# Earlier first load of the second layer's weight tile with separate arrival semaphores, and reordered bank evacuation and row statistics in the attention loop

A Trainium2 kernel in raw Bass, reviewed for correctness before it was run.

## The reference

~~~python
import numpy as np
import jax
import jax.numpy as jnp
def _softmax(x, axis=-1):
    return jax.nn.softmax(x, axis=axis)
def _gelu(x):
    return jax.nn.gelu(x, approximate=True)
def _silu(x):
    return jax.nn.silu(x)
def _sigmoid(x):
    return jax.nn.sigmoid(x)
def _layernorm(x, axis=-1, eps=1e-05):
    m = jnp.mean(x, axis=axis, keepdims=True)
    v = jnp.var(x, axis=axis, keepdims=True)
    return (x - m) / jnp.sqrt(v + eps)
def _scatter_add(tgt, idx, src, axis=0):
    return tgt.at[idx].add(src)
def _segment_sum(src, seg, n):
    return jax.ops.segment_sum(src, seg, n)
kernel_name = 'mk_gnn_resnorm_d2_gnn_r8_21c742'
def setup_inputs(seed: int=0):
    np.random.seed(seed)
    _w = jnp.asarray
    def _rec_inputs():
        import jax
        import jax.numpy as jnp
        _gk = jax.random.key(seed)
        x = -0.0003019 + 1 * jax.random.normal(jax.random.fold_in(_gk, 1), (2500, 1024), jnp.float32)
        src = jax.random.randint(jax.random.fold_in(_gk, 2), (80000,), 0, 2500, jnp.int32)
        dst = jnp.minimum((2500 * jax.random.uniform(jax.random.fold_in(_gk, 3), (80000,)) ** 2.0).astype(jnp.int32), 19999)
        _o = jnp.argsort(dst, stable=True)
        src = src[_o]
        dst = dst[_o]
        edge_weight = jax.random.uniform(jax.random.fold_in(_gk, 12), (80000,), jnp.float32, 0.0, 0.999998)
        return (x, src, dst, edge_weight)
    x, src, dst, edge_weight = _rec_inputs()
    def _L0_gnn_setup():
        import jax, jax.numpy as jnp
        import numpy as np
        N, IN_FEAT, OUT_FEAT, HEADS, E = (2500, 1024, 256, 4, 40000)
        NEG_SLOPE = 0.2
        key = jax.random.key(seed)
        k1, k2, k3, k4, k5, k6 = jax.random.split(key, 6)
        h = jax.random.normal(k1, (N, IN_FEAT), dtype=jnp.float32)
        src = jax.random.randint(k2, (E,), 0, N, dtype=jnp.int32)
        dst = jax.random.randint(k3, (E,), 0, N, dtype=jnp.int32)
        W = jax.random.normal(k4, (HEADS, IN_FEAT, OUT_FEAT), dtype=jnp.float32) * (1.0 / np.sqrt(IN_FEAT))
        a_l = jax.random.normal(k5, (HEADS, OUT_FEAT), dtype=jnp.float32) * (1.0 / np.sqrt(OUT_FEAT))
        a_r = jax.random.normal(k6, (HEADS, OUT_FEAT), dtype=jnp.float32) * (1.0 / np.sqrt(OUT_FEAT))
        return {'h': h, 'W': W, 'a_l': a_l, 'a_r': a_r, 'src': src, 'dst': dst}
    _L0_gnn_all = _L0_gnn_setup()
    _L0_gnn_in = {k: v for k, v in _L0_gnn_all.items() if k in ('W', 'a_l', 'a_r')}
    del _L0_gnn_all
    def _L1_gnn_setup():
        import jax, jax.numpy as jnp
        import numpy as np
        N_NODES = 2500
        N_EDGES = 40000
        F_IN = 1024
        F_OUT = 1024
        key = jax.random.key(seed)
        k1, k2, k3, k4, k5 = jax.random.split(key, 5)
        x = jax.random.normal(k1, (N_NODES, F_IN), dtype=jnp.float32)
        std = 1.0 / np.sqrt(F_OUT)
        W = jax.random.uniform(k2, (F_IN, F_OUT), minval=-std, maxval=std, dtype=jnp.float32)
        edge_w = jax.random.uniform(k3, (N_EDGES,), dtype=jnp.float32)
        src = jax.random.randint(k4, (N_EDGES,), 0, N_NODES, dtype=jnp.int32)
        dst = jax.random.randint(k5, (N_EDGES,), 0, N_NODES, dtype=jnp.int32)
        return {'x': x, 'W': W, 'edge_w': edge_w, 'src': src, 'dst': dst}
    _L1_gnn_all = _L1_gnn_setup()
    _L1_gnn_in = {k: v for k, v in _L1_gnn_all.items() if k in ('W',)}
    del _L1_gnn_all
    return {'x': x, 'src': src, 'dst': dst, 'edge_weight': edge_weight, 'L0_gnn_W': _L0_gnn_in['W'], 'L0_gnn_a_l': _L0_gnn_in['a_l'], 'L0_gnn_a_r': _L0_gnn_in['a_r'], 'L1_gnn_W': _L1_gnn_in['W']}
def reference(x, src, dst, edge_weight, L0_gnn_W, L0_gnn_a_l, L0_gnn_a_r, L1_gnn_W):
    import jax
    import jax.numpy as jnp
    def _L0_gnn_ref(h, W, a_l, a_r, src, dst):
        import jax, jax.numpy as jnp
        import numpy as np
        N, IN_FEAT, OUT_FEAT, HEADS, E = (2500, 1024, 256, 4, 40000)
        NEG_SLOPE = 0.2
        z = jnp.einsum('ni,hif->nhf', h, W)
        el = jnp.einsum('nhf,hf->nh', z, a_l)
        er = jnp.einsum('nhf,hf->nh', z, a_r)
        e = jax.nn.leaky_relu(el[src] + er[dst], NEG_SLOPE)
        m = jax.ops.segment_max(e, dst, num_segments=N)
        ex = jnp.exp(e - m[dst])
        s = jax.ops.segment_sum(ex, dst, num_segments=N)
        alpha = ex / s[dst]
        out = jax.ops.segment_sum(alpha[:, :, None] * z[src], dst, num_segments=N)
        return out.reshape(N, HEADS * OUT_FEAT)
    def _L1_gnn_ref(x, W, edge_w, src, dst):
        import jax, jax.numpy as jnp
        import numpy as np
        N_NODES = 2500
        N_EDGES = 40000
        F_IN = 1024
        F_OUT = 1024
        support = jnp.matmul(x, W)
        messages = support[src] * edge_w[:, None]
        out = jax.ops.segment_sum(messages, dst, num_segments=N_NODES)
        return out
    x = _layernorm(x + _L0_gnn_ref(x, L0_gnn_W, L0_gnn_a_l, L0_gnn_a_r, src, dst), axis=-1)
    x = _layernorm(x + _L1_gnn_ref(x, L1_gnn_W, edge_weight, src, dst), axis=-1)
    return x
_drawn_inputs = setup_inputs
def setup_inputs(seed=0):
    import zlib
    import numpy as np
    out = dict(_drawn_inputs(seed))
    spreads = {}
    factors = {}
    for name, (base, spread) in spreads.items():
        noise = np.random.default_rng([zlib.crc32(name.encode()), seed]).standard_normal(out[name].shape)
        drawn = base * np.exp(spread * noise) if base else spread * noise
        out[name] = jnp.asarray(drawn.astype(out[name].dtype))
    for name, factor in factors.items():
        out[name] = (out[name] * factor).astype(out[name].dtype)
    return out
~~~

## The kernel before

This version passed the check below.

Parts that the change does not touch are left out, as marked.

~~~python
import concourse.bass as bass
from concourse import mybir
from contextlib import ExitStack
def gat_gcn_resnorm(nc, x, src, dst, edge_weight, W0, a_l, a_r, W1, out):
    f32, f32r = mybir.dt.float32, mybir.dt.float32r
    bf16, f16, i32 = mybir.dt.bfloat16, mybir.dt.float16, mybir.dt.int32
    ALU, ACT, AX = mybir.AluOpType, mybir.ActivationFunctionType, mybir.AxisListType
    N, F = x.shape
    H, _, FH = W0.shape
    E = src.shape[0]
    T = 125
    NT = N // T
    KF = F // 128
    HALF = F // 2
    FA = FH + 1
    C = E // 128
    CB = C // T
    WD = 25
    WC = WD * NT
    WT = T // WD
    NW = N // WD
    SUBS = (13, 12)
    NS = len(SUBS)
    SUB0 = [sum(SUBS[:k]) for k in range(NS)]
    NB = 2 * NS * WT
    BATCH = 4
    PAIR = 2
    NP = 2
    CPAD = C + NP * PAIR - 1
    PARTS = 3
    R = PARTS * H
    BIG = 1.0e30
    ROUND = 12582912.0
    SLOPE = 0.2
    EPS = 1e-5
    ROUNDS_MAX = NW * NS * C
    PER_TILE = WT * NS
    SHARES = [1] * (PER_TILE - 1) + [NT - PER_TILE + 1]
    SHARE = [(sum(SHARES[:n]), sum(SHARES[:n + 1])) for n in range(PER_TILE)]
    POOL_FROM = 2
    AHEAD = 2
    PEAKS_TURN = NT - 6
    LOGITS_TURN = NT - AHEAD - 1
    assert sum(SHARES) == NT and N == NT * T and E == C * 128 and C == CB * T and NW <= 128 and WC <= 512 and sum(SUBS) == WD
    w2_dram = nc.dram_tensor("w2_dram", (NT, T, NT * T), f32, kind="Internal").ap()
    xraw_dram = nc.dram_tensor("xraw_dram", (NT, T, F), f32, kind="Internal").ap()
    range_dram = nc.dram_tensor("range_dram", (NW, 2 * NS), i32, kind="Internal").ap()
    x_t = x.rearrange("(t p) f -> t p f", p=T)
    out_t = out.rearrange("(t p) f -> t p f", p=T)
    def tile_of(dram, t):
        return dram[bass.ds(t, 1)].rearrange("o p f -> (o p) f")
    ctx = ExitStack()
    with ctx:
        def sem(name):
            return ctx.enter_context(nc.semaphore(name))
        SIZE = {f32: 4, f32r: 4, i32: 4, bf16: 2, f16: 2}
        BASE = (nc.sbuf_base + 31) // 32 * 32
        LIMIT = nc.sbuf_top - BASE
        class Region:
            def __init__(self, at):
                self.at = at
            def __call__(self, name, shape, dt=f32):
# ... lines 63 to 67 left out
                self.at += n
                assert self.at <= LIMIT, (name, self.at)
                return t
        every = Region(0)
        ident = every("ident", [128, 128])
        ident_b = every("ident_b", [128, 128], bf16)
# ... lines 74 to 77 left out
        spread = every("spread", [128, 3])
        l0 = Region(every.at)
        key = l0("key", [128, CPAD])
        low = l0("low", [128, CPAD])
# ... lines 82 to 85 left out
        rng = l0("rng", [128, 8])
        rng_i = l0("rng_i", [128, 2 * NS], i32)
        elr = l0("elr", [128, NT, 2 * H])
        part_f = l0("part_f", [128, NT, 2, H])
# ... lines 90 to 93 left out
        after_z = l0.at
        prodp = Region(after_z)
        w_hi = prodp("w_hi", [128, KF, F], f32r)
        w_lo = prodp("w_lo", [128, KF, F], f32r)
# ... lines 98 to 104 left out
        prod = prodp("prod", [T, F])
        prep = Region(after_z - 4 * NT * H * FA)
        raw_i = prep("raw_i", [T, 2, CB, 128], i32)
        whi_r = prep("parts_b", [T, CB, 128], bf16)
        edge = prep("edge", [T, 9, CB, 128])
        w_raw = prep("w_raw", [128, KF, F])
        assert prep.at <= after_z
        prep1 = Region(after_z + 4 * KF * F)
        diag = prep1("diag", [T, 2 * CB, T])
        ones = prep1("ones", [128, 128])
        iota_i = prep1("iota_i", [128, C], i32)
        lane_i = prep1("lane_i", [128, 1], i32)
        agg = Region(after_z)
        count = agg("count", [T, 2, NT, T])
        wsum = agg("wsum", [T, NT, T])
# ... lines 120 to 136 left out
        xsum = agg("xsum", [T, F])
        l1 = Region(every.at)
        assert agg.at <= prodp.at - 4 * 3 * F
        sup_hi, sup_lo = [], []
        for n in range(2):
            sup_hi.append(l1(f"sup_hi{n}", [T, NT, HALF], f32r))
            second_lo = l1.at
            sup_lo.append(l1(f"sup_lo{n}", [T, NT, HALF], f32r))
        after_sup = l1.at
        l1p = Region(after_sup)
        w1_hi = l1p("w1_hi", [128, KF, HALF], f32r)
        w1_lo = l1p("w1_lo", [128, KF, HALF], f32r)
        yT_hi = [l1p(f"yT_hi{b}", [128, KF, T], f32r) for b in range(2)]
        yT_lo = [l1p(f"yT_lo{b}", [128, KF, T], f32r) for b in range(2)]
        early = Region((LIMIT - 4 * (KF * HALF + 2 * F)) // 32 * 32)
        assert agg.at <= early.at
        w1_raw = [early("w1_raw0", [128, KF, HALF]), Region(second_lo)("w1_raw1", [128, KF, HALF])]
        assert l1p.at <= early.at
        yt = [early(f"yt{b}", [T, F]) for b in range(2)]
        l1a = Region(after_sup)
        w2_raw = [l1a(f"w2_raw{b}", [T, NT, T]) for b in range(2)]
        NG = 4
        GS = NT // NG
        w2_hi = [l1a(f"w2_hi{g}", [T, GS, T], f32r) for g in range(NG)]
        w2_lo = [l1a(f"w2_lo{g}", [T, GS, T], f32r) for g in range(NG)]
        yres = [l1a(f"yres{b}", [T, F]) for b in range(2)]
        ysum = l1a("ysum", [T, F])
        ynew = l1a("ynew", [T, F])
        ps = ctx.enter_context(nc.psum_tensor("ps", [128, 8, 512], f32))
        COUNT, WSUM, SCORE = 4, 5, 6
        EL_BANKS = (0, 1, 2, 3, SCORE)
        assert 2 * NT == 8 * len(EL_BANKS)
        def bf_view(bank):
            return ps[:, bank, :].bitcast(bf16)
        names = """edges_in weights_in attn_in const_made const_self range_out range_in
            edge_made edge_turned edge_kept diag_made range_spread w_hi_made w_lo_made elr_made
            x0_in x1_in turned xT_hi_made xT_lo_made product z_kept z_kept_act elc_made el_turned lrow_made
            batch_s_made batch_made batch_w_act batch_w_pool batch_used pair_s_made pair_made pair_w_act pair_w_pool pair_used bank_kept absent_made reach_made peak_part wsum_free w2_out
            peak_made peak_turned top_made q_made q_turned qrow_made scores exp_done emax_done prob_done
            agg_done agg_kept res_in res_free xsum_made xsum_out xsum_free chain chain_pool
            rstd_var rstd_std w1_in0 w1_in1 w1_hi_made w1_split
            y0_in y1_in y_norm y_turned yT_hi_made yT_lo_made y_product sup_hi_made sup_lo_made
            w2_in0 w2_in1 w2_hi_made w2_lo_made group_used l1_agg l1_agg_kept l1_var l1_std l1_made l1_out
            l1_free""".split()
        S = {n: sem(n) for n in names}
        block = ctx.enter_context(nc.Block())
        def load_bounds(eng, regs, tile):
            eng.load(regs, ranges[0:1, bass.ds(NB * tile, NB)])
        def first_of(eng, regs, n):
            return eng.snap(regs[2 * n], min_val=0, max_val=C - BATCH)
        def end_of(eng, regs, n):
            return eng.snap(regs[2 * n + 1], min_val=0, max_val=C)
        @block.sync
        def _(sp):
            sp.dma_start(raw_i[:, 0], src.rearrange("(b r k) -> r b k", b=CB, r=T)).then_inc(S["edges_in"], 16)
            sp.dma_start(raw_i[:, 1], dst.rearrange("(b r k) -> r b k", b=CB, r=T)).then_inc(S["edges_in"], 16)
            sp.dma_start(edge[:, 0], edge_weight.rearrange("(b r k) -> r b k", b=CB, r=T)).then_inc(S["edges_in"], 16)
            for b, arrived in enumerate((S["x0_in"], S["x1_in"])):
# ... lines 195 to 200 left out
            with sp.Fori(1, NT // 2) as i:
                for b, arrived in enumerate((S["x0_in"], S["x1_in"])):
                    sp.wait_ge(S["turned"], 2 * i + b - 1)
                    sp.dma_start(xt[b][:, :], tile_of(x_t, 2 * i + b)).then_inc(arrived, 16)
            sp.wait_ge(S["range_out"], 1)
            sp.dma_start(range_dram, rng_i[0:NW, :]).then_inc(S["range_in"], 16)
# ... lines 207 to 214 left out
            def weights_out(t):
                sp.wait_ge(S["bank_kept"], WT * t + WT + 1)
                sp.dma_start(tile_of(w2_dram, t), wsum.rearrange("p s d -> p (s d)")).then_inc(S["w2_out"], 16)
                sp.wait_ge(S["w2_out"], 16 * t + 16)
                sp.sem_inc(S["wsum_free"], 1)
            def rows_in_out(t):
                sp.wait_ge(S["xsum_made"], t + 1)
                sp.dma_start(tile_of(xraw_dram, t), xsum[:, :]).then_inc(S["xsum_out"], 16)
                sp.wait_ge(S["xsum_out"], 16 * t + 16)
                sp.sem_inc(S["xsum_free"], 1)
            def residual_in(t):
                sp.wait_ge(S["res_free"], t + 1)
                sp.dma_start(xres[:, :], tile_of(x_t, t)).then_inc(S["res_in"], 16)
            sp.sem_inc(S["wsum_free"], 1)
            sp.sem_inc(S["xsum_free"], 1)
# ... lines 230 to 232 left out
                weights_out(t + 1)
                rows_in_out(t)
            residual_in(NT - 1)
            for b, arrived in enumerate((S["y0_in"], S["y1_in"])):
                sp.dma_start(yt[b][:, :], tile_of(xraw_dram, b)).then_inc(arrived, 16)
            rows_in_out(NT - 1)
            sp.wait_ge(S["rstd_var"], 1)
            sp.wait_ge(S["xsum_free"], NT + 1)
            for n in range(2):
                if n:
                    w1_half_in(1)
                with sp.Fori(1 - n, NT // 2) as i:
                    for b, arrived in enumerate((S["y0_in"], S["y1_in"])):
                        sp.wait_ge(S["y_turned"], NT * n + 2 * i + b + 1)
                        sp.dma_start(yt[b][:, :], tile_of(xraw_dram, 2 * i + b)).then_inc(arrived, 16)
            sp.wait_ge(S["sup_lo_made"], 2 * NT)
            sp.wait_ge(S["sup_hi_made"], 2 * NT)
            arrived1 = (S["w2_in0"], S["w2_in1"])
            def tile_in(t, b):
                sp.dma_start(w2_raw[b].rearrange("p s d -> p (s d)"), tile_of(w2_dram, t)).then_inc(arrived1[b], 16)
                sp.dma_start(yres[b][:, :], tile_of(xraw_dram, t)).then_inc(arrived1[b], 16)
            def tile_out(t):
                sp.wait_ge(S["l1_made"], t + 1)
                sp.dma_start(tile_of(out_t, t), ynew[:, :]).then_inc(S["l1_out"], 16)
                sp.wait_ge(S["l1_out"], 16 * t + 16)
                sp.sem_inc(S["l1_free"], 1)
            sp.sem_inc(S["l1_free"], 1)
            for b in range(2):
                tile_in(b, b)
            with sp.Fori(0, NT // 2 - 1) as i:
                for b in range(2):
                    sp.wait_ge(S["l1_agg_kept"], 2 * i + b + 3)
                    tile_in(2 * i + b + 2, b)
                    tile_out(2 * i + b)
            for b in range(2):
                tile_out(NT - 2 + b)
            sp.wait_ge(S["l1_out"], 16 * NT)
        @block.gpsimd
        def _(pool):
            n = [0]
            def link(ins):
                n[0] += 1
                ins.then_inc(S["const_self"], 1)
                pool.wait_ge(S["const_self"], n[0])
            link(pool.iota(iota_i[:], pattern=[[1, C]], base=0, channel_multiplier=0))
            link(pool.iota(lane_i[:], pattern=[[0, 1]], base=0, channel_multiplier=1))
            link(pool.tensor_copy(iota_f[:], iota_i[:]))
            link(pool.tensor_copy(iota[:], iota_i[:, 0:WC]))
# ... lines 281 to 319 left out
            def batch(n):
                pool.wait_ge(S["batch_s_made"], pool.snap(batches, min_val=0, max_val=NW * NS) + 1)
                pool.reg_add(batches, batches, 1)
                weigh(batch_hots[n % 2], first_of(pool, regs, n), BATCH, S["batch_w_pool"])
# ... lines 324 to 340 left out
            def windows(a):
                for n in range(PER_TILE):
                    rest(n)
                    if n + 1 < PER_TILE:
                        batch(n + 1)
                    else:
                        load_bounds(pool, regs, a + 1)
                        batch(0)
                    if n >= NS:
                        reaches(a, n // NS - 1, n % NS)
                for half in range(2):
                    reaches(a, WT - 1, half)
            def softmax_rows(a):
# ... lines 354 to 378 left out
                for j in range(PARTS):
                    part = qc[:, :, j * H:(j + 1) * H]
                    link_a(pool.tensor_copy(part, q[:, :, :]))
                    if j < PARTS - 1:
                        link_a(pool.tensor_tensor(q[:, :, :], q[:, :, :], part, ALU.subtract))
                assert m[0] == POOL_LINKS, m[0]
                pool.sem_inc(S["q_made"], 1)
            POOL_LINKS = 15
# ... lines 387 to 404 left out
        def _(pe):
# ... lines 406 to 463 left out
            def part_of_window(a, n):
                if n % NS == 0:
                    pe.wait_ge(S["bank_kept"], WT * a + n // NS + 1)
                count_chunks(batch_hots[n % 2], BATCH, n % NS, PER_TILE * a + n + 1,
                             ("batch_made", "batch_w_act", "batch_w_pool", "batch_used"), True)
# ... lines 469 to 492 left out
            def attend(t, s):
# ... lines 494 to 499 left out
                last.then_inc(S["agg_done"], 1)
            def tile(t, counting):
                for n, (s0, s1) in enumerate(SHARE):
                    if counting:
                        part_of_window(t + 1, n)
                    for s in range(s0, s1):
                        if s + AHEAD < NT:
                            scores(t, s + AHEAD)
                        elif counting:
                            if s + AHEAD == NT:
                                pe.wait_ge(S["qrow_made"], t + 2)
                            scores(t + 1, s + AHEAD - NT)
                        if counting and s == PEAKS_TURN:
                            turn_peaks(t + 1)
                        if counting and s == LOGITS_TURN:
                            turn_logits(t + 1)
                        attend(t, s)
            load_bounds(pe, regs, 0)
            for n in range(PER_TILE):
                part_of_window(0, n)
                if n == 3:
# ... lines 521 to 531 left out
            with pe.Fori(0, NT - 1) as t:
                load_bounds(pe, regs, t + 1)
                tile(t, True)
            tile(NT - 1, False)
            pe.wait_ge(S["agg_kept"], H * NT + H)
            ys = (S["y0_in"], S["y1_in"])
            pe.sem_inc(S["y_turned"], 2)
            for n in range(2):
                pe.wait_ge(S["y_norm"], NT * n + 1)
                turn(pe, yt, ys, 16 * (NT // 2) * n + 16, 0, 0, S["y_turned"])
                def features1(i, final):
                    for b in range(2):
                        t = 2 * i + b
                        pe.wait_ge(S["yT_lo_made"], NT * n + t + 1)
                        if not (final and b):
                            pe.wait_ge(S["y_norm"], NT * n + t + 2)
                            turn(pe, yt, ys, 16 * (NT // 2) * n + 16 * i + 16 + 16 * b, t + 1, 1 - b, S["y_turned"])
                        for k in range(KF):
                            last = three_products(pe, ps[0:T, 2 + b, :], yT_hi[b][:, k, :], yT_lo[b][:, k, :],
                                                  w1_hi[:, k, :], w1_lo[:, k, :], k == 0, k == KF - 1)
                        last.then_inc(S["y_product"], 1)
                with pe.Fori(0, NT // 2 - 1) as i:
                    features1(i, False)
                features1(NT // 2 - 1, True)
            pe.wait_ge(S["sup_lo_made"], 2 * NT)
            pe.sem_inc(S["group_used"], NG)
            with pe.Fori(0, NT // 2) as i:
                for b in range(2):
                    t = 2 * i + b
                    pe.wait_ge(S["l1_agg_kept"], t + 1)
                    for g in range(NG):
                        pe.wait_ge(S["w2_lo_made"], NG * t + g + 1)
                        for s in range(GS):
                            for n in range(2):
                                last = three_products(pe, ps[0:T, 2 * b + n, :], w2_hi[g][:, s, :], w2_lo[g][:, s, :],
                                                      sup_hi[n][:, GS * g + s, :], sup_lo[n][:, GS * g + s, :],
                                                      g == 0 and s == 0, g == NG - 1 and s == GS - 1)
                        last.then_inc(S["group_used"], 1)
        @block.scalar
        def _(act):
# ... lines 572 to 579 left out
            def features(i, final):
                for b in range(2):
                    t = 2 * i + b
                    if not (final and b):
                        turned_hi(S["turned"], t + 2, xT_hi[1 - b], S["xT_hi_made"])
                    act.wait_ge(S["product"], t + 1)
                    act.activation(z[:, bass.ds(t, 1), H // 2:, 0:FH].rearrange("p o h f -> p (o h) f"),
                                   ps[0:T, 3 + 2 * b, :].rearrange("p (h f) -> p h f", h=H // 2), ACT.Copy).then_inc(S["z_kept_act"], 1)
            with act.Fori(0, NT // 2 - 1) as i:
                features(i, False)
            features(NT // 2 - 1, True)
            act.wait_ge(S["z_kept"], NT)
# ... lines 592 to 598 left out
            def weigh(hots, c, chunks, done):
                for i in range(chunks):
                    for j in range(2):
                        if (chunks == PAIR and i == 0 and j == 0) or (chunks == BATCH and i >= POOL_FROM and j == 1):
                            continue
                        last = act.activation(hots.w[j][:, i, :], hots.s[:, i, :], ACT.Copy, scale=weight[j][:, bass.ds(c + i, 1)])
                last.then_inc(done, 1)
            def batch(a, n):
                act.wait_ge(S["batch_s_made"], PER_TILE * a + n + 1)
                weigh(batch_hots[n % 2], first_of(act, regs, n), BATCH, S["batch_w_act"])
            def rest(n):
                act.reg_add(more, regs[2 * n], BATCH)
                with act.If_lt(more, regs[2 * n + 1]):
                    with act.Fori(act.snap(more, min_val=BATCH, max_val=C), end_of(act, regs, n), NP * PAIR) as c:
                        for b in range(NP):
                            act.wait_ge(S["pair_s_made"], act.snap(pairs, min_val=0, max_val=ROUNDS_MAX) + 2)
                            weigh(pair_hots[b], c + b * PAIR, PAIR, S["pair_w_act"])
                            act.reg_add(pairs, pairs, 1)
            def keep_banks(a, par, w):
                if w == 0:
                    act.wait_ge(S["wsum_free"], a + 1)
                act.wait_ge(S["batch_used"], PER_TILE * a + NS * w + NS + 2)
                act.wait_ge(S["pair_used"], act.snap(pairs, min_val=0, max_val=ROUNDS_MAX) + NP)
                at = slice(w * WD, (w + 1) * WD)
                act.activation(count[:, bass.ds(par, 1), :, at].rearrange("p o s d -> p d (o s)"),
                               ps[0:T, COUNT, 0:WC].rearrange("p (d s) -> p d s", d=WD), ACT.Copy)
                act.activation(wsum[:, :, at].rearrange("p s d -> p d s"),
                               ps[0:T, WSUM, 0:WC].rearrange("p (d s) -> p d s", d=WD), ACT.Copy).then_inc(S["bank_kept"], 1)
            def exps(t, s):
                act.wait_ge(S["scores"], NT * t + s + 1)
                act.wait_ge(S["prob_done"], NT * t + s + 1)
                act.activation(e_both[s % 2][:, :, :], ps[0:T, SCORE:SCORE + 2, 0:H * T], ACT.Exp).then_inc(S["exp_done"], 1)
            def count_ahead(a, n):
                rest(n)
                if n + 1 < PER_TILE:
                    batch(a, n + 1)
                else:
                    load_bounds(act, regs, a + 1)
                    batch(a + 1, 0)
            def tile(t, counting):
                for n, (s0, s1) in enumerate(SHARE):
                    if counting:
                        count_ahead(t + 1, n)
                    for s in range(s0, s1):
                        if s + AHEAD < NT:
                            exps(t, s + AHEAD)
                        elif counting:
                            exps(t + 1, s + AHEAD - NT)
                        if counting and s == s0 and n % NS == NS - 1:
                            keep_banks(t + 1, (t + 1) & 1, n // NS)
            load_bounds(act, regs, 0)
            batch(0, 0)
            for n in range(PER_TILE):
                count_ahead(0, n)
                if n % NS == NS - 1:
                    keep_banks(0, 0, n // NS)
            for s in range(AHEAD):
                exps(0, s)
            with act.Fori(0, NT - 1) as t:
                tile(t, True)
            tile(NT - 1, False)
            act.wait_ge(S["rstd_var"], 1)
            act.activation(rstd[0:T, :], rstd[0:T, :], ACT.Sqrt).then_inc(S["rstd_std"], 1)
            for n in range(2):
# ... lines 663 to 667 left out
                act.wait_ge(S["w1_split"], 2 * n + 2)
                turned_hi(S["y_turned"], NT * n + 3, yT_hi[0], S["yT_hi_made"])
                def features1(i, final):
                    for b in range(2):
                        t = 2 * i + b
                        if not (final and b):
                            turned_hi(S["y_turned"], NT * n + t + 4, yT_hi[1 - b], S["yT_hi_made"])
                        act.wait_ge(S["y_product"], NT * n + t + 1)
                        act.activation(sup_hi[n][:, bass.ds(t, 1), :].rearrange("p o f -> p (o f)"),
                                       ps[0:T, 2 + b, :], ACT.Copy).then_inc(S["sup_hi_made"], 1)
                with act.Fori(0, NT // 2 - 1) as i:
                    features1(i, False)
                features1(NT // 2 - 1, True)
            act.wait_ge(S["sup_lo_made"], 2 * NT)
            arrived1 = (S["w2_in0"], S["w2_in1"])
            def split_hi(t, b, arrivals):
                act.wait_ge(arrived1[b], 32 * arrivals)
                for g in range(NG):
                    act.wait_ge(S["group_used"], NG * t + g + 1)
                    act.activation(w2_hi[g][:, :, :], w2_raw[b][:, GS * g:GS * g + GS, :], ACT.Copy).then_inc(S["w2_hi_made"], 1)
            def pair(i, final):
                for b in range(2):
                    t = 2 * i + b
                    if not (final and b):
                        split_hi(t + 1, 1 - b, i + 1 + b)
                    act.wait_ge(S["l1_var"], t + 1)
                    act.activation(spread[0:T, 1:2], spread[0:T, 0:1], ACT.Sqrt).then_inc(S["l1_std"], 1)
            split_hi(0, 0, 1)
            with act.Fori(0, NT // 2 - 1) as i:
                pair(i, False)
            pair(NT // 2 - 1, True)
        @block.vector
        def _(dve):
# ... lines 701 to 763 left out
            def find_ranges():
                for k in range(NS):
                    lo, hi = rng[0:NW, 0:1], rng[0:NW, 1:2]
                    link(dve.tensor_scalar(lo, lane[0:NW, :], 1.0 * WD, 1.0 * SUB0[k], ALU.mult, ALU.add))
# ... lines 768 to 780 left out
                dve.sem_inc(S["range_out"], 1)
            def features(i, link_i, begin=False, final=False):
                for b in range(2):
                    t = 2 * i + b
                    if not (final and b):
                        turned_lo(S["xT_hi_made"], t + 2, xT_hi[1 - b], xT_lo[1 - b], S["xT_lo_made"])
                    if begin and b == 1:
                        find_ranges()
                    dve.wait_ge(S["product"], t + 1)
                    dve.tensor_copy(z[:, bass.ds(t, 1), 0:H // 2, 0:FH].rearrange("p o h f -> p (o h) f"),
                                    ps[0:T, 2 + 2 * b, :].rearrange("p (h f) -> p h f", h=H // 2)).then_inc(S["z_kept"], 1)
                    if not (final and b):
                        el_er(t, link_i)
            def el_er(t, link_i):
# ... lines 795 to 802 left out
            EL_LINKS = 8
            features(0, link, begin=True)
            with dve.Fori(1, NT // 2 - 1) as i:
                link_i, m = linker(EL_LINKS, i - 1)
                features(i, link_i)
            assert m[0] == EL_LINKS, m[0]
            n_chain[0] += EL_LINKS * (NT // 2 - 2)
            features(NT // 2 - 1, link, final=True)
# ... lines 811 to 825 left out
            def make_hots(hots, c, chunks, n, done_s, done):
                w, k = n // NS, n % NS
                for i in range(chunks):
                    last = dve.tensor_scalar(hots.s[:, i, :], iota[:, 0:T], low[:, bass.ds(c + i, 1)], None, ALU.is_equal)
# ... lines 830 to 837 left out
            def batch(a, n):
                dve.wait_ge(S["batch_used"], PER_TILE * a + n + 1)
                make_hots(batch_hots[n % 2], first_of(dve, regs, n), BATCH, n, S["batch_s_made"], S["batch_made"])
            def rest(n):
                dve.reg_add(more, regs[2 * n], BATCH)
                with dve.If_lt(more, regs[2 * n + 1]):
                    with dve.Fori(dve.snap(more, min_val=BATCH, max_val=C), end_of(dve, regs, n), NP * PAIR) as c:
                        for b in range(NP):
                            dve.wait_ge(S["pair_used"], dve.snap(pairs, min_val=0, max_val=ROUNDS_MAX) + 1)
                            make_hots(pair_hots[b], c + b * PAIR, PAIR, n, S["pair_s_made"], S["pair_made"])
                            dve.reg_add(pairs, pairs, 1)
            def count_ahead(a, n, link_t):
                rest(n)
                if n + 1 < PER_TILE:
                    batch(a, n + 1)
                else:
                    dve.wait_ge(S["batch_made"], PER_TILE * a + PER_TILE)
                    dve.wait_ge(S["pair_made"], dve.snap(pairs, min_val=0, max_val=ROUNDS_MAX) + 1)
                    link_t(dve.tensor_scalar(key[:, 0:C], key[:, 0:C], -1.0 * T * NT, None, ALU.add))
# ... lines 857 to 863 left out
            def peaks(a, w, half):
                dve.wait_ge(S["reach_made"], 2 * (WT * a + w) + half + 2)
                h0, h1 = half * H // 2, (half + 1) * H // 2
                dve.tensor_reduce(peak[:, h0:h1, w * WD:(w + 1) * WD], reach[:, h0:h1].rearrange("p h s d -> p h d s"), AX.X,
                                  ALU.max).then_inc(S["peak_part"], 1)
                if w == WT - 1 and half:
                    dve.wait_ge(S["peak_part"], 2 * (WT * a + WT) + 1)
                    dve.sem_inc(S["peak_made"], 1)
# ... lines 872 to 911 left out
            def window_peaks(a, n):
                v = n // NS - 1
                if n % NS == 0:
                    if v >= 1:
                        peaks(a, v - 1, 1)
# ... lines 917 to 920 left out
            def tile(t, counting, link_t, first_tile=False):
                par = t & 1
                for n, (s0, s1) in enumerate(SHARE):
                    w = n // NS
                    if counting:
                        count_ahead(t + 1, n, link_t)
                    for s in range(s0, s1):
                        if counting and s == LOGITS_TURN + 1:
                            logits(t + 1)
                        if not first_tile and s == 0:
                            rows(t - 1, link_t)
                        if s + 1 < NT:
                            probs(t, par, s + 1)
                        elif counting:
                            probs(t + 1, (t + 1) & 1, 0)
                        if not first_tile and s == 1:
                            row_stats(t - 1, link_t)
                        if not counting:
                            continue
                        if s == s0:
                            window_peaks(t + 1, n)
                        if n == PER_TILE - 1:
                            if s == s0 + 1:
                                peaks(t + 1, WT - 2, 1)
                                no_edge(t + 1, (t + 1) & 1, WT - 1)
                            if s == PEAKS_TURN - 1:
                                for half in range(2):
                                    peaks(t + 1, WT - 1, half)
                            if s == PEAKS_TURN:
                                top(t + 1)
            def logit_parts():
# ... lines 952 to 968 left out
            dve.sem_inc(S["elr_made"], 1)
            for n in range(PER_TILE):
                count_ahead(0, n, link)
                if n == 1:
                    logit_parts()
# ... lines 974 to 982 left out
            probs(0, 0, 0)
            tile(0, True, link, first_tile=True)
            LINKS = 8
            with dve.Fori(1, NT - 1) as t:
                link_t, m = linker(LINKS, t - 1)
                tile(t, True, link_t)
            assert m[0] == LINKS, m[0]
            n_chain[0] += LINKS * (NT - 2)
            tile(NT - 1, False, link)
            rows(NT - 1, link)
            row_stats(NT - 1, link)
# ... lines 994 to 1000 left out
            for n in range(2):
# ... lines 1002 to 1015 left out
                def features1(i, final):
                    for b in range(2):
                        t = 2 * i + b
                        if not (final and b):
                            turned_lo(S["yT_hi_made"], NT * n + t + 2, yT_hi[1 - b], yT_lo[1 - b], S["yT_lo_made"])
                        if not final:
                            norm(t + 2, b, first_in + 16 * i + 16)
                        dve.wait_ge(S["sup_hi_made"], NT * n + t + 1)
                        dve.tensor_tensor(sup_lo[n][:, bass.ds(t, 1), :].rearrange("p o f -> p (o f)"), ps[0:T, 2 + b, :],
                                          sup_hi[n][:, bass.ds(t, 1), :].rearrange("p o f -> p (o f)").bitcast(f32),
                                          ALU.subtract).then_inc(S["sup_lo_made"], 1)
                with dve.Fori(0, NT // 2 - 1) as i:
                    features1(i, False)
                features1(NT // 2 - 1, True)
            dve.sem_inc(S["l1_agg_kept"], 2)
            dve.wait_ge(S["sup_lo_made"], 2 * NT)
            arrived1 = (S["w2_in0"], S["w2_in1"])
            def split_lo(t, b, arrivals):
                dve.wait_ge(arrived1[b], 32 * arrivals)
                for g in range(NG):
                    dve.wait_ge(S["w2_hi_made"], NG * t + g + 1)
                    dve.tensor_tensor(w2_lo[g][:, :, :], w2_raw[b][:, GS * g:GS * g + GS, :], w2_hi[g][:, :, :].bitcast(f32),
                                      ALU.subtract).then_inc(S["w2_lo_made"], 1)
            def rows1(t, b, link_1):
                mean, r = normed(t)
                link_1(dve.tensor_scalar(yres[b][:, :], yres[b][:, :], mean, r, ALU.subtract, ALU.mult))
                dve.wait_ge(S["group_used"], NG * t + 2 * NG)
                for n in range(2):
                    last = dve.tensor_tensor(ysum[:, n * HALF:(n + 1) * HALF], ps[0:T, 2 * b + n, :],
                                             yres[b][:, n * HALF:(n + 1) * HALF], ALU.add)
                link_1(last)
                for n in range(2):
                    link_1(dve.bn_stats(stats[0:T, n, :], ysum[:, n * HALF:(n + 1) * HALF]))
                dve.sem_inc(S["l1_agg_kept"], 1)
                link_1(dve.bn_aggr(moments1[0:T, :], stats[0:T].rearrange("p n s -> p (n s)")))
                dve.tensor_scalar(spread[0:T, 0:1], moments1[0:T, 1:2], EPS, None, ALU.add).then_inc(S["l1_var"], 1)
                dve.wait_ge(S["l1_std"], t + 1)
                link_1(dve.reciprocal(spread[0:T, 2:3], spread[0:T, 1:2]))
                dve.wait_ge(S["l1_free"], t + 1)
                dve.tensor_scalar(ynew[:, :], ysum[:, :], moments1[0:T, 0:1], spread[0:T, 2:3], ALU.subtract,
                                  ALU.mult).then_inc(S["l1_made"], 1)
                dve.wait_ge(S["l1_made"], t + 1)
            def pair(i, final):
                for b in range(2):
                    t = 2 * i + b
                    if not (final and b):
                        split_lo(t + 1, 1 - b, i + 1 + b)
                    link_1, m = linker(L1_LINKS, t)
                    rows1(t, b, link_1)
                    assert m[0] == L1_LINKS, m[0]
            L1_LINKS = 6
            split_lo(0, 0, 1)
            with dve.Fori(0, NT // 2 - 1) as i:
                pair(i, False)
            pair(NT // 2 - 1, True)
_INS = ["x", "src", "dst", "edge_weight", "L0_gnn_W", "L0_gnn_a_l", "L0_gnn_a_r", "L1_gnn_W"]
def kernel(**inputs):
    import numpy as np
    import concourse.bacc as bacc
    from concourse.bass_utils import run_bass_kernel_spmd
    nc = bacc.Bacc("TRN2", target_bir_lowering=False, num_devices=1, dynamic_dma_scratch_size=1024)
    arrays, args = {}, []
    for name in _INS:
        a = np.ascontiguousarray(inputs[name])
        arrays[f"in_{name}"] = a
        args.append(nc.dram_tensor(f"in_{name}", a.shape, mybir.dt.from_np(a.dtype), kind="ExternalInput").ap())
    out = nc.dram_tensor("out", inputs["x"].shape, mybir.dt.float32, kind="ExternalOutput").ap()
# ... lines 1083 to 1086 left out
~~~

## The change

The change lets the first weight tile of the second layer's aggregation load before the feature product has drained. It places `w2_raw0` at the top of SBUF, over staging buffers that are dead by then, and gives the residual rows their own arrival semaphores so that splitting a tile need not wait for them. In the attention loop, ScalarE evacuates the first window's count banks right after its last weighting. VectorE moves the row statistics to a later turn, so the PE is held up less at the start of each tile.

~~~diff
--- before.py
+++ after.py
@@ -153,16 +153,19 @@
         w1_raw = [early("w1_raw0", [128, KF, HALF]), Region(second_lo)("w1_raw1", [128, KF, HALF])]
         assert l1p.at <= early.at
         yt = [early(f"yt{b}", [T, F]) for b in range(2)]
         l1a = Region(after_sup)
-        w2_raw = [l1a(f"w2_raw{b}", [T, NT, T]) for b in range(2)]
+        first_raw = Region((LIMIT - 4 * NT * T) // 32 * 32)
+        assert l1p.at <= first_raw.at
+        w2_raw = [first_raw("w2_raw0", [T, NT, T]), l1a("w2_raw1", [T, NT, T])]
         NG = 4
         GS = NT // NG
         w2_hi = [l1a(f"w2_hi{g}", [T, GS, T], f32r) for g in range(NG)]
         w2_lo = [l1a(f"w2_lo{g}", [T, GS, T], f32r) for g in range(NG)]
         yres = [l1a(f"yres{b}", [T, F]) for b in range(2)]
         ysum = l1a("ysum", [T, F])
         ynew = l1a("ynew", [T, F])
+        assert l1a.at <= (LIMIT - 4 * NT * T) // 32 * 32
         ps = ctx.enter_context(nc.psum_tensor("ps", [128, 8, 512], f32))
         COUNT, WSUM, SCORE = 4, 5, 6
         EL_BANKS = (0, 1, 2, 3, SCORE)
         assert 2 * NT == 8 * len(EL_BANKS)
@@ -175,9 +178,9 @@
             peak_made peak_turned top_made q_made q_turned qrow_made scores exp_done emax_done prob_done
             agg_done agg_kept res_in res_free xsum_made xsum_out xsum_free chain chain_pool
             rstd_var rstd_std w1_in0 w1_in1 w1_hi_made w1_split
             y0_in y1_in y_norm y_turned yT_hi_made yT_lo_made y_product sup_hi_made sup_lo_made
-            w2_in0 w2_in1 w2_hi_made w2_lo_made group_used l1_agg l1_agg_kept l1_var l1_std l1_made l1_out
+            w2_in0 w2_in1 res1_in0 res1_in1 w2_hi_made w2_lo_made group_used l1_agg l1_agg_kept l1_var l1_std l1_made l1_out
             l1_free""".split()
         S = {n: sem(n) for n in names}
         block = ctx.enter_context(nc.Block())
         def load_bounds(eng, regs, tile):
@@ -244,26 +247,32 @@
                 with sp.Fori(1 - n, NT // 2) as i:
                     for b, arrived in enumerate((S["y0_in"], S["y1_in"])):
                         sp.wait_ge(S["y_turned"], NT * n + 2 * i + b + 1)
                         sp.dma_start(yt[b][:, :], tile_of(xraw_dram, 2 * i + b)).then_inc(arrived, 16)
+            arrived1 = (S["w2_in0"], S["w2_in1"])
+            res_arrived1 = (S["res1_in0"], S["res1_in1"])
+            def weights1_in(t, b):
+                sp.dma_start(w2_raw[b].rearrange("p s d -> p (s d)"), tile_of(w2_dram, t)).then_inc(arrived1[b], 16)
+            def residual1_in(t, b):
+                sp.dma_start(yres[b][:, :], tile_of(xraw_dram, t)).then_inc(res_arrived1[b], 16)
+            sp.wait_ge(S["y_turned"], 2 * NT + 2)
+            weights1_in(0, 0)
             sp.wait_ge(S["sup_lo_made"], 2 * NT)
             sp.wait_ge(S["sup_hi_made"], 2 * NT)
-            arrived1 = (S["w2_in0"], S["w2_in1"])
-            def tile_in(t, b):
-                sp.dma_start(w2_raw[b].rearrange("p s d -> p (s d)"), tile_of(w2_dram, t)).then_inc(arrived1[b], 16)
-                sp.dma_start(yres[b][:, :], tile_of(xraw_dram, t)).then_inc(arrived1[b], 16)
             def tile_out(t):
                 sp.wait_ge(S["l1_made"], t + 1)
                 sp.dma_start(tile_of(out_t, t), ynew[:, :]).then_inc(S["l1_out"], 16)
                 sp.wait_ge(S["l1_out"], 16 * t + 16)
                 sp.sem_inc(S["l1_free"], 1)
             sp.sem_inc(S["l1_free"], 1)
+            weights1_in(1, 1)
             for b in range(2):
-                tile_in(b, b)
+                residual1_in(b, b)
             with sp.Fori(0, NT // 2 - 1) as i:
                 for b in range(2):
                     sp.wait_ge(S["l1_agg_kept"], 2 * i + b + 3)
-                    tile_in(2 * i + b + 2, b)
+                    weights1_in(2 * i + b + 2, b)
+                    residual1_in(2 * i + b + 2, b)
                     tile_out(2 * i + b)
             for b in range(2):
                 tile_out(NT - 2 + b)
             sp.wait_ge(S["l1_out"], 16 * NT)
@@ -627,25 +636,27 @@
             def exps(t, s):
                 act.wait_ge(S["scores"], NT * t + s + 1)
                 act.wait_ge(S["prob_done"], NT * t + s + 1)
                 act.activation(e_both[s % 2][:, :, :], ps[0:T, SCORE:SCORE + 2, 0:H * T], ACT.Exp).then_inc(S["exp_done"], 1)
-            def count_ahead(a, n):
+            def count_ahead(a, n, keep=False):
                 rest(n)
+                if keep:
+                    keep_banks(a, a & 1, n // NS)
                 if n + 1 < PER_TILE:
                     batch(a, n + 1)
                 else:
                     load_bounds(act, regs, a + 1)
                     batch(a + 1, 0)
             def tile(t, counting):
                 for n, (s0, s1) in enumerate(SHARE):
                     if counting:
-                        count_ahead(t + 1, n)
+                        count_ahead(t + 1, n, keep=n == NS - 1)
                     for s in range(s0, s1):
                         if s + AHEAD < NT:
                             exps(t, s + AHEAD)
                         elif counting:
                             exps(t + 1, s + AHEAD - NT)
-                        if counting and s == s0 and n % NS == NS - 1:
+                        if counting and s == s0 and n % NS == NS - 1 and n != NS - 1:
                             keep_banks(t + 1, (t + 1) & 1, n // NS)
             load_bounds(act, regs, 0)
             batch(0, 0)
             for n in range(PER_TILE):
@@ -680,9 +691,9 @@
                 features1(NT // 2 - 1, True)
             act.wait_ge(S["sup_lo_made"], 2 * NT)
             arrived1 = (S["w2_in0"], S["w2_in1"])
             def split_hi(t, b, arrivals):
-                act.wait_ge(arrived1[b], 32 * arrivals)
+                act.wait_ge(arrived1[b], 16 * arrivals)
                 for g in range(NG):
                     act.wait_ge(S["group_used"], NG * t + g + 1)
                     act.activation(w2_hi[g][:, :, :], w2_raw[b][:, GS * g:GS * g + GS, :], ACT.Copy).then_inc(S["w2_hi_made"], 1)
             def pair(i, final):
@@ -932,9 +943,9 @@
                         if s + 1 < NT:
                             probs(t, par, s + 1)
                         elif counting:
                             probs(t + 1, (t + 1) & 1, 0)
-                        if not first_tile and s == 1:
+                        if not first_tile and s == PER_TILE + 1:
                             row_stats(t - 1, link_t)
                         if not counting:
                             continue
                         if s == s0:
@@ -1030,14 +1041,15 @@
             dve.sem_inc(S["l1_agg_kept"], 2)
             dve.wait_ge(S["sup_lo_made"], 2 * NT)
             arrived1 = (S["w2_in0"], S["w2_in1"])
             def split_lo(t, b, arrivals):
-                dve.wait_ge(arrived1[b], 32 * arrivals)
+                dve.wait_ge(arrived1[b], 16 * arrivals)
                 for g in range(NG):
                     dve.wait_ge(S["w2_hi_made"], NG * t + g + 1)
                     dve.tensor_tensor(w2_lo[g][:, :, :], w2_raw[b][:, GS * g:GS * g + GS, :], w2_hi[g][:, :, :].bitcast(f32),
                                       ALU.subtract).then_inc(S["w2_lo_made"], 1)
-            def rows1(t, b, link_1):
+            def rows1(t, b, arrivals, link_1):
+                dve.wait_ge((S["res1_in0"], S["res1_in1"])[b], 16 * arrivals)
                 mean, r = normed(t)
                 link_1(dve.tensor_scalar(yres[b][:, :], yres[b][:, :], mean, r, ALU.subtract, ALU.mult))
                 dve.wait_ge(S["group_used"], NG * t + 2 * NG)
                 for n in range(2):
@@ -1060,9 +1072,9 @@
                     t = 2 * i + b
                     if not (final and b):
                         split_lo(t + 1, 1 - b, i + 1 + b)
                     link_1, m = linker(L1_LINKS, t)
-                    rows1(t, b, link_1)
+                    rows1(t, b, i + 1, link_1)
                     assert m[0] == L1_LINKS, m[0]
             L1_LINKS = 6
             split_lo(0, 0, 1)
             with dve.Fori(0, NT // 2 - 1) as i:
~~~

## The check

The check is the build for the chip, then a run in the instruction-level simulator with its race detector on. The run must end, and the outputs must be finite and agree with the reference within bounds. The ways it can end:

A. it passes
B. a data race: two accesses to the same memory (SBUF, PSUM or DRAM) that nothing orders, a PSUM bank conflict among them
C. a semaphore race: a wait that different increments can meet, or an increment or clear that is not ordered with a wait and can change what the wait sees
D. deadlock or hang: instructions wait on each other for ever, whether the build finds the cycle, the simulator stops, or the run times out
E. NaN or inf turns up in an output or on the way
F. wrong values: finite, but they differ from the reference by more than the check allows
G. a read of memory that was never written or still holds another tile's data, or an access out of bounds
H. the build refuses the kernel: no space, an operand or instruction that the hardware rules do not allow, or a check of the builder such as low-precision accumulation
I. the chip stops the program with an error

## The review, before the run

The constants are NT=20, T=125, KF=8, HALF=512, PER_TILE=10, NS=2, WT=5. SHARE is nine single turns followed by (9, 20).

**Place of `w2_raw0`.** It takes 10000 bytes per partition at the top of SBUF. `early` starts at LIMIT-24576, so `w1_raw0` ends at LIMIT-8192 and `yt0`, `yt1` fill the rest. The new tile covers both `yt` buffers and the last 1808 bytes of `w1_raw0`.
- `sp.wait_ge(S["y_turned"], 2 * NT + 2)` asks for 42. The PE adds 2 at the start and 20 turns in each of two halves, so 42 is reached exactly when the last `yt` read has finished.
- The VectorE writes of `yt` precede that, because the PE waits `y_norm` up to 40 before the last turn. The `yt` loads are waited for through `ys`.
- The `w1_raw0` reads precede it through `w1_split`, then ScalarE's `yT_hi_made`, then `yT_lo_made`, which the PE awaits.
- `w2_dram` tile 0 is complete, since `weights_out` waits for its own DMA.

**Space.** `l1p.at` is `every.at` + 163840 + 48768. The new assert wants that below about LIMIT-10016. If the 1024-byte DMA scratch leaves LIMIT near 228352, `every` may hold about 5.7 KB. Its visible tiles take about 0.8 KB, and the four omitted lines look like small statistics tiles. `l1a` ends at about after_sup+46624, below the end of `l1p`. This is not fully visible, so a small build risk remains.

**Arrival counts.** `w2_in*` now gains 16 per tile.
- `split_hi(0, 0, 1)` waits 16. In `pair`, tile 2i+1 waits 16(i+1) on semaphore 1, and tile 2i+2 waits 16(i+2) on semaphore 0. VectorE mirrors this.
- `rows1(t, b, i + 1, link_1)` waits 16(i+1) on `res1_in[b]`, which is right for tile 2i+b.
- Reloads follow `l1_agg_kept >= 2i+b+3`, which with the initial 2 means `rows1(2i+b)` is past its reads. Only one DMA per semaphore is in flight, so partial increments of two transfers cannot mix, the hazard the Trainium skill's "DMA: Bandwidth & Descriptors" describes.

**Moved `keep_banks` (least trusted).** At n=1 ScalarE now blocks before `batch(t+1, 2)` and `exps(t, 3)`.
- It waits for `batch_used` at 10(t+1)+4, `pair_used`, and `wsum_free` at t+2.
- To finish part 1 the PE needs `scores(t,2)`, which depends on `exps(t,1)` from the previous tile. It needs `attend(t,0)`, whose `probs(t,0)` also dates from the previous tile. It needs ScalarE's `batch(t+1,1)` and `rest(1)`, both issued earlier.
- VectorE reaches `rest(1)` after `rows(t-1)` and `probs(t,1)`, and neither needs `exps(t,3)`. No cycle appears.
- `wsum_free` at t+2 needs `weights_out(t)`. That needs banks kept in tile t-1 and `xsum_made` for t-2, made in VectorE's tile t-1 even if `row_stats` is what signals it.
- `pairs` has the same value at the new spot, since only `rest` changes it.
- `bank_kept` still gains five per tile: `n != NS - 1` removes the old call. The PE's n=2 wait for 5a+2 is met.

**The `count` buffer.** `keep_banks(t+1, ...)` overwrites the parity of tile t-1. The old order had `exps(t,3)` before it. The remaining `exps(t,2)` waits `prob_done >= 20t+3`. With the two initial credits that double-buffered `e_both` implies, `probs(t,0)` is done, and so is `probs(t-1,19)`. The batch and pair waits also run through the PE, which awaited `probs(t,0)` in `attend(t,0)`.

**`row_stats` at s=11.** This turn lies in (9, 20), so it runs once per tile, also when `counting` is false. `xsum` is next written by `rows(t)` in the following tile. The total of 8 links per trip is unchanged, and the chain values follow emission order. The last call after the loop stays.

**Numerics.** No arithmetic changed. Semaphore names number about 90 of the 256 on the core, of which some are reserved.

Chances: A 86%, B 4%, C 1%, D 4%, E 1%, F 1%, G 1%, H 2%, I 0%.

Forecast: A

## The result

The version passed the check.

## Which parts matter

Each of these was run through the same check:

- the change without its part at lines 684 to 936 (from `act.wait_ge(arrived1[b], 32 * arrivals)`) of the kernel before: deadlocked ("DeadlockException: Deadlock detected! / simulate(): machine quiescent with 44 timeline(s) still parked — deadlock: /   core 0 I-12126: parked on SemWait { wait: SyncWait { sync_type: semaphore, id: 180, ant_name: Some("w2_hi_made"), wait_mode: sem_ge_imm, wait_value: Some(1), wait_reg: None }, receive_overhead_ns: 7 }")
- the change without its part at lines 1034 to 1064 (from `dve.wait_ge(arrived1[b], 32 * arrivals)`) of the kernel before: deadlocked ("DeadlockException: Deadlock detected! / simulate(): machine quiescent with 41 timeline(s) still parked — deadlock: /   core 0 I-12125: parked on SemWait { wait: SyncWait { sync_type: semaphore, id: 176, ant_name: Some("w2_in0"), wait_mode: sem_ge_imm, wait_value: Some(32), wait_reg: None }, receive_overhead_ns: 11 }")

## Why

The version holds because the early load, the split counts and the moved evacuation each keep an ordering that the code still states. The two runs with a part left out bear only on the counts.

**Arrival counts.** Before the change, each tile's weight and residual loads raised the same semaphore, by 32 per tile. Now `weights1_in` adds 16 to `arrived1[b]` and `residual1_in` adds 16 to `res_arrived1[b]`. All consumers had to follow.

The code order matters here. SP issues `weights1_in(0, 0)` before the loop and `weights1_in(2 * i + b + 2, b)` inside it. At i=0, b=0 that second load stands behind a wait for `l1_agg_kept` at 3. VectorE gives 2 before `split_lo(0, 0, 1)` and the third only inside `rows1`, which follows it. So `w2_in0` holds 16, and a wait for 32 there cannot be met.

- With the part from line 1034 left out, the printed waiter is on `w2_in0` at 32. It fits VectorE's `split_lo(0, 0, 1)`, since the changed ScalarE passes its 16 and next stops at `group_used` 5. VectorE waits for SP's load of tile 2, and SP waits for VectorE's `rows1`.
- With the part from line 684 left out, ScalarE's `split_hi(0, 0, 1)` needs 32, so it raises no `w2_hi_made`. VectorE then parks on `w2_hi_made` at 1, as printed, and SP again waits for `l1_agg_kept`. That part also holds the `row_stats` move, but the printed wait is explained by the old count alone.

**Residual arrival.** `dve.wait_ge((S["res1_in0"], S["res1_in1"])[b], 16 * arrivals)` now guards `yres`. With the weights counted apart, no other line shown orders VectorE's read of tile 0's residual rows behind that DMA. Dropping only this wait should leave a race; not run, because the second run also restored the old count and stopped earlier.

**Early load.** `w2_raw0` overlaps both `yt` tiles and the tail of `w1_raw0`. `sp.wait_ge(S["y_turned"], 2 * NT + 2)` asks for 42: 2 from the PE at the start and 20 turns in each half. That is the last `yt` read. `w1_raw0` is done earlier, through `w1_split` and the `yT` chain. `w1_hi`, `w1_lo` and `yT` are still live, and `assert l1p.at <= first_raw.at` keeps the new tile above them. A wait lower than 42 would let the load overwrite a `yt` tile still to be turned; not run.

**Moved `keep_banks`.** At n=1 ScalarE waits for `batch_used` at 10a+4, where a is t+1. In the PE's order the two parts precede `scores(t, 3)`, so they do not depend on the later `exps(t, 3)`. ScalarE's own batch 1 and `rest(1)` come before the wait. `pairs` has the same value at either place, and `n != NS - 1` removes the old call, so `bank_kept` still rises five times per tile. Keeping both calls would make it rise six times and release the PE too early; not run.

**Row statistics.** `s == PER_TILE + 1` is 11, inside the last share (9, 20), so the call happens once per tile and the chain still has 8 links.

The evidence does not settle whether the two moves in the attention loop matter. Neither was removed alone, and no timing is shown.

## On a chip

The pass does not show that the earlier load or the moved calls save time, since no timing is printed. The Trainium skill's "PSUM — Partial Sum Buffer" says the chip raises an error when two engines touch one bank and quadrant together. The waits around `keep_banks` in the code order those accesses, but no chip run is shown.

## The review in hindsight

The forecast was right. The deciding step was the arrival count: "`w2_in*` now gains 16 per tile", checked against `split_hi`, its VectorE mirror and the `res1_in` wait over every trip. Both runs with a part left out deadlock at that place, so the count was load-bearing.

The review put its least trust in the moved `keep_banks`, and closed it by following the PE's order at n=1 and the unchanged value of `pairs`. That holds as far as the printed code goes.

One small slip: the overlap of `w2_raw0` with `w1_raw0` is given as 1808 bytes. `// 32 * 32` makes it 1792 or 1824, which changes nothing.

## What to carry to other kernels

When one semaphore that counted two DMAs is split into two, recount every consumer on every engine: a wait left at the old multiple deadlocks as soon as the next load depends on that consumer, as both runs with a part left out show. Give the transfer that moved off the semaphore its own wait. The Trainium skill's "DMA: Bandwidth & Descriptors" says only the full 16 of a DMA means its data has landed, so where a wait takes less than the total of the loads in flight, keep one semaphore per slot in flight.
